# A change to a kernel

A Trainium2 kernel in Tile. Each change is traced through the code before it is run; then its result is given, and at the end why.

## The reference

~~~python
import numpy as np
import jax
import jax.numpy as jnp
def _softmax(x, axis=-1):
    return jax.nn.softmax(x, axis=axis)
def _gelu(x):
    return jax.nn.gelu(x, approximate=True)
def _silu(x):
    return jax.nn.silu(x)
def _sigmoid(x):
    return jax.nn.sigmoid(x)
def _layernorm(x, axis=-1, eps=1e-5):
    m = jnp.mean(x, axis=axis, keepdims=True)
    v = jnp.var(x, axis=axis, keepdims=True)
    return (x - m) / jnp.sqrt(v + eps)
def _scatter_add(tgt, idx, src, axis=0):
    return tgt.at[idx].add(src)
def _segment_sum(src, seg, n):
    return jax.ops.segment_sum(src, seg, n)
kernel_name = 'mk_adj_preln_d2_adj_512_3f3451'
def setup_inputs(seed: int = 0):
    np.random.seed(seed)
    _w = jnp.asarray
    def _rec_inputs():
        import jax
        import jax.numpy as jnp
        _gk = jax.random.key(seed)
        x = -0.0002928 + 1 * jax.random.normal(jax.random.fold_in(_gk, 1), (32, 512, 512), jnp.float32)
        _a = jax.random.bernoulli(jax.random.fold_in(_gk, 2), 0.0078125, (512, 512))
        _af = _a.astype(jnp.float32)
        adj = _af
        return x, adj
    x, adj = _rec_inputs()
    def _L0_gnn_setup():
        import jax, jax.numpy as jnp
        import numpy as np
        B, N, D, H = (4, 2048, 512, 8)
        HD = D // H
        key = jax.random.key(seed)
        ks = jax.random.split(key, 10)
        x = jax.random.normal(ks[0], (B, N, D), dtype=jnp.float32)
        adj = (jax.random.uniform(ks[1], (N, N)) < 0.1).astype(jnp.float32)
        s = 1.0 / np.sqrt(D)
        Wq = jax.random.normal(ks[2], (D, D), dtype=jnp.float32) * s
        Wk = jax.random.normal(ks[3], (D, D), dtype=jnp.float32) * s
        Wv = jax.random.normal(ks[4], (D, D), dtype=jnp.float32) * s
        Wo = jax.random.normal(ks[5], (D, D), dtype=jnp.float32) * s
        bq = jnp.zeros((D,), jnp.float32)
        bk = jnp.zeros((D,), jnp.float32)
        bv = jnp.zeros((D,), jnp.float32)
        bo = jnp.zeros((D,), jnp.float32)
        return {'x': x, 'adj': adj, 'Wq': Wq, 'bq': bq, 'Wk': Wk, 'bk': bk, 'Wv': Wv, 'bv': bv, 'Wo': Wo, 'bo': bo}
    _L0_gnn_all = _L0_gnn_setup()
    _L0_gnn_in = {k: v for k, v in _L0_gnn_all.items() if k in ('Wq', 'bq', 'Wk', 'bk', 'Wv', 'bv', 'Wo', 'bo', )}
    del _L0_gnn_all
    def _L1_gnn_setup():
        import jax, jax.numpy as jnp
        import numpy as np
        ALPHA = 0.2
        key = jax.random.key(seed)
        k0, k1, k2, k3 = jax.random.split(key, 4)
        B, N, C, F = (64, 1024, 512, 512)
        x = jax.random.normal(k0, (B, N, C), dtype=jnp.float32)
        W = jax.random.normal(k1, (C, F), dtype=jnp.float32) * (1.414 / np.sqrt(C + F))
        a = jax.random.normal(k2, (2 * F, 1), dtype=jnp.float32) * (1.414 / np.sqrt(2 * F + 1))
        beta = jnp.ones((1,), dtype=jnp.float32)
        mask = (jax.random.uniform(k3, (N, N)) < 0.3).astype(jnp.float32)
        return {'x': x, 'W': W, 'a': a, 'beta': beta, 'mask': mask}
    _L1_gnn_all = _L1_gnn_setup()
    _L1_gnn_in = {k: v for k, v in _L1_gnn_all.items() if k in ('W', 'a', 'beta', )}
    del _L1_gnn_all
    return {
        "x": x,
        "adj": adj,
        "L0_gnn_Wq": _L0_gnn_in["Wq"],
        "L0_gnn_bq": _L0_gnn_in["bq"],
        "L0_gnn_Wk": _L0_gnn_in["Wk"],
        "L0_gnn_bk": _L0_gnn_in["bk"],
        "L0_gnn_Wv": _L0_gnn_in["Wv"],
        "L0_gnn_bv": _L0_gnn_in["bv"],
        "L0_gnn_Wo": _L0_gnn_in["Wo"],
        "L0_gnn_bo": _L0_gnn_in["bo"],
        "L1_gnn_W": _L1_gnn_in["W"],
        "L1_gnn_a": _L1_gnn_in["a"],
        "L1_gnn_beta": _L1_gnn_in["beta"],
    }
def reference(x, adj, L0_gnn_Wq, L0_gnn_bq, L0_gnn_Wk, L0_gnn_bk, L0_gnn_Wv, L0_gnn_bv, L0_gnn_Wo, L0_gnn_bo, L1_gnn_W, L1_gnn_a, L1_gnn_beta):
    import jax
    import jax.numpy as jnp
    def _L0_gnn_ref(x, adj, Wq, bq, Wk, bk, Wv, bv, Wo, bo):
        import jax, jax.numpy as jnp
        import numpy as np
        B, N, D, H = (4, 2048, 512, 8)
        HD = D // H
        b, n, d = x.shape
        q = (x @ Wq + bq).reshape(b, n, H, HD)
        k = (x @ Wk + bk).reshape(b, n, H, HD)
        v = (x @ Wv + bv).reshape(b, n, H, HD)
        scores = jnp.einsum('bqhd,bkhd->bhqk', q, k) / jnp.sqrt(jnp.float32(HD))
        scores = scores + (1.0 - adj)[None, None, :, :] * -1000000000.0
        attn = jax.nn.softmax(scores, axis=-1)
        out = jnp.einsum('bhqk,bkhd->bqhd', attn, v).reshape(b, n, d)
        return out @ Wo + bo
    def _L1_gnn_ref(x, W, a, beta, mask):
        import jax, jax.numpy as jnp
        import numpy as np
        ALPHA = 0.2
        F_ = W.shape[1]
        h = jnp.einsum('bnc,cf->bnf', x, W)
        a1, a2 = (a[:F_, 0], a[F_:, 0])
        s1 = jnp.einsum('bnf,f->bn', h, a1)
        s2 = jnp.einsum('bnf,f->bn', h, a2)
        e = jax.nn.leaky_relu(s1[:, :, None] + s2[:, None, :], negative_slope=ALPHA)
        e = e * mask[None, :, :]
        att = jax.nn.softmax(e, axis=2)
        h_prime = jnp.einsum('bij,bjf->bif', att, h)
        return jax.nn.elu(h_prime + beta * h)
    h = jnp.maximum(_layernorm(x, axis=-1), 0.0)
    x = x + _L0_gnn_ref(h, adj, L0_gnn_Wq, L0_gnn_bq, L0_gnn_Wk, L0_gnn_bk, L0_gnn_Wv, L0_gnn_bv, L0_gnn_Wo, L0_gnn_bo)
    h = jnp.maximum(_layernorm(x, axis=-1), 0.0)
    x = x + _L1_gnn_ref(h, L1_gnn_W, L1_gnn_a, L1_gnn_beta, adj)
    return x
~~~

## The kernel

This version passes the check below. Lines that stand in the diff are not repeated here, as marked.

~~~python
from contextlib import ExitStack
import concourse.bass as bass
import concourse.tile as tile
from concourse import mybir
from concourse.bass import ts
# ... lines 6 to 18 stand in the diff
def kernel_body(
    ctx: ExitStack,
    tc: tile.TileContext,
    x: bass.AP,
    adj: bass.AP,
    Wq: bass.AP,
    bq: bass.AP,
    Wk: bass.AP,
    bk: bass.AP,
    Wv: bass.AP,
    bv: bass.AP,
    Wo: bass.AP,
    bo: bass.AP,
    W: bass.AP,
    a: bass.AP,
    beta: bass.AP,
    out: bass.AP,
# ... lines 36 to 292 stand in the diff
]
_OUTS = [((32, 512, 512), "float32")]
def kernel(**inputs):
    import numpy as _np
    import concourse.bacc as _bacc
    import concourse.tile as _tile
    from concourse import mybir as _mybir
    from concourse.bass_utils import run_bass_kernel_spmd as _run
    nc = _bacc.Bacc("TRN2", target_bir_lowering=False, num_devices=1)
    arrays, args = {}, []
    for name in _INS:
        a = _np.ascontiguousarray(inputs[name])
        arrays[f"in_{name}_dram"] = a
        args.append(nc.dram_tensor(f"in_{name}_dram", a.shape, _mybir.dt.from_np(a.dtype), kind="ExternalInput").ap())
    for i, (shape, dtype) in enumerate(_OUTS):
        dt = _mybir.dt.from_np(_np.dtype(dtype))
        args.append(nc.dram_tensor(f"out_{i}_dram", shape, dt, kind="ExternalOutput").ap())
    with _tile.TileContext(nc) as tc:
        kernel_body(tc, *args)
    r = _run(nc, [arrays], core_ids=[0])
    got = tuple(r.results[0][f"out_{i}_dram"] for i in range(len(_OUTS)))
    return got[0]
~~~

## The check

Each version is built for the chip and then run in the instruction-level simulator with its race detector on. The run must end, and the outputs must be finite and agree with the reference within bounds. A version can fail by a data race, a semaphore race, a deadlock, NaN or inf, wrong values, a read of memory that it has not written, or a refusal by the build. The simulator fills memory that was never written with NaN and refuses most reads of bytes that still belong to an earlier tile. Tile gives a tile its slot at its first write; tiles of one tag take their slots in the order in which the code first writes them, while other ready work may be reordered; a deadlock over slots is found when the kernel is built. The race detector takes semaphore waits and drains, with what follows from them, as order. Queue order serves between TensorE's matmuls and transposes, except in the row-tile case below; on another engine it does not order a compute instruction's write after an earlier compute instruction's read, whatever the distance. It also counts as data races, when nothing orders them, two engines on one PSUM bank and 32-partition quadrant, reads included; two matmuls from different row tiles of one tiling mode into one bank and quadrant; and two Pool instructions in which different Q7 cores both read or both write the same 16 partitions, the cores being counted from each operand's start partition. A wait on an engine's compute instruction covers its earlier compute instructions. Most reads of SBUF or PSUM bytes last written under another tensor's name are refused, padding included.

## Change 1, to the kernel above

~~~diff
--- before.py
+++ after.py
@@ -6,13 +6,21 @@
 from concourse.masks import make_identity
 from concourse._compat import with_exitstack
 F32 = mybir.dt.float32
+BF16 = mybir.dt.bfloat16
+I32 = mybir.dt.int32
 AF = mybir.ActivationFunctionType
 ALU = mybir.AluOpType
+AX = mybir.AxisListType
+PE_ONLY = {mybir.EngineType.PE}
 P = 128
+HD = 64
 NEG = -1e9
 EPS = 1e-5
 ALPHA = 0.2
 BIG = 3.0e38
+LIM0 = 30.0
+LIM1 = 40.0
+GROUP = 8
 def bcast_rows(ap, n):
     return bass.AP(tensor=ap.tensor, offset=ap.offset, ap=[[0, P], [1, n]])
 @with_exitstack
@@ -36,257 +44,550 @@
 ):
     nc = tc.nc
     B, N, D = x.shape
-    HD = 64
     T = N // P
     C = D // P
-    NPAIR = D // (2 * HD)
+    NP = D // P
     const = ctx.enter_context(tc.tile_pool(name="const", bufs=1))
-    work = ctx.enter_context(tc.tile_pool(name="work", bufs=2))
-    psum = ctx.enter_context(tc.tile_pool(name="psum", bufs=2, space=bass.MemoryType.PSUM))
-    def load_x(b):
-        xt = work.tile([P, T, D], F32, name="x", tag="x", bufs=2)
-        nc.sync.dma_start(xt, x[b].rearrange("(t p) d -> p t d", p=P))
-        return xt
-    x_next = load_x(0)
+    def ctile(shape, name, dt=F32):
+        return const.tile(shape, dt, name=name, tag=name)
     def load_w(ap, name):
-        w = const.tile([P, C, D], F32, name=name, tag=name)
+        w = ctile([P, C, D], name)
         nc.scalar.dma_start(w, ap.rearrange("(c p) f -> p c f", p=P))
         return w
     wq, wk, wv = load_w(Wq, "wq"), load_w(Wk, "wk"), load_w(Wv, "wv")
-    adj_sb = const.tile([P, T, N], F32, name="adj_sb", tag="adj_sb")
-    nc.sync.dma_start(adj_sb, adj.rearrange("(t p) k -> p t k", p=P))
     wo, w1 = load_w(Wo, "wo"), load_w(W, "w1")
-    bq_c = const.tile([P, C], F32, name="bq_c", tag="bq_c")
-    bk_c = const.tile([P, C], F32, name="bk_c", tag="bk_c")
-    for dst, src in ((bq_c, bq), (bk_c, bk)):
+    bq_c, bk_c, bv_c = ctile([P, C], "bq_c"), ctile([P, C], "bk_c"), ctile([P, C], "bv_c")
+    for dst, src in ((bq_c, bq), (bk_c, bk), (bv_c, bv)):
         nc.gpsimd.dma_start(
             dst, bass.AP(tensor=src.tensor, offset=src.offset, ap=[[1, P], [P, C]]),
             allow_slow_non_contiguous=True,
         )
-    bv_b = const.tile([P, D], F32, name="bv_b", tag="bv_b")
-    nc.gpsimd.dma_start(bv_b, bcast_rows(bv, D))
-    bo_b = const.tile([P, D], F32, name="bo_b", tag="bo_b")
-    nc.gpsimd.dma_start(bo_b, bcast_rows(bo, D))
-    beta_b = const.tile([P, 1], F32, name="beta_b", tag="beta_b")
+    beta_b = ctile([P, 1], "beta_b")
     nc.gpsimd.dma_start(beta_b, bcast_rows(beta, 1))
-    a_b = []
-    for g in range(2):
-        r = work.tile([P, D], F32, name=f"a_{g}", tag="pr", bufs=16)
-        nc.gpsimd.dma_start(r, bass.AP(tensor=a.tensor, offset=a.offset + g * D, ap=[[0, P], [1, D]]))
-        a_b.append(r)
-    ident = const.tile([P, P], F32, name="ident", tag="ident")
+    ident = ctile([P, P], "ident")
     make_identity(nc, ident)
-    mhalf = const.tile([P, T], F32, name="mhalf", tag="mhalf")
+    ones = ctile([P, P], "ones")
+    nc.gpsimd.memset(ones, 1.0)
+    mhalf = ctile([P, T], "mhalf")
     nc.gpsimd.memset(mhalf, -0.5)
-    nmask = const.tile([P, T, N], F32, name="nmask", tag="nmask")
-    nc.vector.tensor_scalar(nmask, adj_sb, -1.0, 1.0, op0=ALU.mult, op1=ALU.add)
-    nc.vector.tensor_scalar_mul(nmask, nmask, NEG)
-    wa = const.tile([P, 2, C], F32, name="wa", tag="wa")
-    wa2 = const.tile([P, C, P], F32, name="wa2", tag="wa2")
-    for c in range(C):
+    adjT = ctile([P, T, N], "adjT", BF16)
+    nmT = ctile([P, T, N], "nmT", BF16)
+    edge8 = ctile([P, N], "edge8")
+    wa1_r, wa2_r = ctile([P, D], "wa1_r"), ctile([P, D], "wa2_r")
+    c_row = ctile([P, D], "c_row")
+    qm, km = ctile([P, C, N], "qm", BF16), ctile([P, C, N], "km", BF16)
+    bmax = ctile([P, N], "bmax")
+    smax = ctile([P, 2 * T], "smax")
+    bad = ctile([P, T], "bad")
+    kv = ctile([P, C, 32], "kv")
+    flag = ctile([1, 1], "flag", I32)
+    def row_bcast(psum, work, col, name):
+        dg = work.tile([P, T, P], F32, name="dg" + name, tag="dg", bufs=1)
+        nc.vector.tensor_tensor(
+            dg, ident.unsqueeze(1).to_broadcast([P, T, P]),
+            col.unsqueeze(2).to_broadcast([P, T, P]), op=ALU.mult,
+        )
+        p = psum.tile([P, N], F32, name="pb" + name, tag="mm")
+        nc.tensor.matmul(p, ones, dg.rearrange("p t n -> p (t n)"), start=True, stop=True)
+        return p
+    with tc.tile_pool(name="setup", bufs=1) as work, tc.tile_pool(
+        name="setup_psum", bufs=2, space=bass.MemoryType.PSUM
+    ) as psum:
+        adj_sb = work.tile([P, T, N], F32, name="adj_sb", tag="adj_sb")
+        nc.sync.dma_start(adj_sb, adj.rearrange("(t p) k -> p t k", p=P))
+        deg = work.tile([P, T], F32, name="deg", tag="deg")
+        nc.vector.tensor_reduce(deg, adj_sb, axis=AX.X, op=ALU.max)
+        e0 = work.tile([P, T], F32, name="e0", tag="e0")
+        nc.vector.tensor_scalar(e0, deg, 0.0, 1.0, op0=ALU.is_equal, op1=ALU.mult)
+        sq = work.tile([P, T, N], F32, name="sq", tag="sq")
+        nc.vector.scalar_tensor_tensor(sq, adj_sb, -1.0, adj_sb, op0=ALU.add, op1=ALU.mult)
+        nc.vector.tensor_reduce(bad, sq, axis=AX.X, op=ALU.max, apply_absolute_value=True)
+        pe0 = row_bcast(psum, work, e0, "e0")
+        e0_r = work.tile([P, N], F32, name="e0_r", tag="e0_r")
+        nc.scalar.copy(e0_r, pe0)
+        nc.vector.tensor_scalar(edge8, e0_r, -(HD ** -0.5), HD ** -0.5, op0=ALU.mult, op1=ALU.add)
+        for k in range(T):
+            p = psum.tile([P, N], F32, name=f"pa_{k}", tag="mm")
+            for t in range(T):
+                nc.tensor.transpose(p[:, ts(t, P)], adj_sb[:, t, ts(k, P)], ident)
+            nc.scalar.copy(adjT[:, k, :], p)
+            m = work.tile([P, N], F32, name=f"m_{k}", tag="m", bufs=2)
+            nc.vector.tensor_tensor(m, p, e0_r, op=ALU.max)
+            nc.vector.tensor_scalar(nmT[:, k, :], m, -NEG, NEG, op0=ALU.mult, op1=ALU.add)
+        wa = work.tile([P, 2, C], F32, name="wa", tag="wa")
         for g in range(2):
-            scr = work.tile([P, D], F32, name="scr", tag="ln", bufs=4)
-            nc.vector.tensor_tensor_reduce(
-                scr, w1[:, c, :], a_b[g], 1.0, 0.0,
-                op0=ALU.mult, op1=ALU.add, accum_out=wa[:, g, c : c + 1],
-            )
-        nc.vector.tensor_copy(wa2[:, c, :], wa[:, 1, c : c + 1].to_broadcast([P, P]))
-    def norm_relu_T(xs, b, layer):
-        u = f"{b}_{layer}"
-        mv = work.tile([P, T, 2], F32, name=f"mv_{u}", tag="mv")
+            ar = work.tile([P, D], F32, name=f"a_{g}", tag="ar", bufs=2)
+            nc.gpsimd.dma_start(ar, bass.AP(tensor=a.tensor, offset=a.offset + g * D, ap=[[0, P], [1, D]]))
+            for c in range(C):
+                scr = work.tile([P, D], F32, name=f"scr_{g}_{c}", tag="scr", bufs=2)
+                nc.vector.tensor_tensor_reduce(
+                    scr, w1[:, c, :], ar, 1.0, 0.0,
+                    op0=ALU.mult, op1=ALU.add, accum_out=wa[:, g, c : c + 1],
+                )
+        for g, dst in ((0, wa1_r), (1, wa2_r)):
+            p = row_bcast(psum, work, wa[:, g, :], f"wa{g}")
+            nc.scalar.copy(dst, p)
+        nc.gpsimd.dma_start(c_row, bcast_rows(bo, D))
+        p = psum.tile([P, D], F32, name="pc", tag="mm")
+        for c in range(C):
+            r = work.tile([P, P], F32, name=f"bvr_{c}", tag="bvr", bufs=2)
+            nc.vector.tensor_copy(r, bv_c[:, c : c + 1].to_broadcast([P, P]))
+            nc.tensor.matmul(p, r, wo[:, c, :], start=c == 0, stop=c == C - 1)
+        nc.vector.tensor_add(c_row, c_row, p)
+        nc.vector.memset(bmax, 0.0)
+        nc.vector.memset(smax, 0.0)
+        nc.vector.memset(kv, 0.0)
+    fast = ExitStack()
+    work = fast.enter_context(tc.tile_pool(name="work", bufs=2))
+    psum = fast.enter_context(tc.tile_pool(name="psum", bufs=2, space=bass.MemoryType.PSUM))
+    def wtile(shape, name, tag, bufs, dt=F32):
+        return work.tile(shape, dt, name=name, tag=tag, bufs=bufs)
+    def stats(src, t, u, mv, rstd):
+        st = wtile([P, 6], f"st_{u}_{t}", "st", 4)
+        nc.vector.bn_stats(st, src)
+        nc.vector.bn_aggr(mv, st)
+        nc.vector.tensor_scalar_add(rstd, mv[:, 1:2], EPS)
+        nc.gpsimd.tensor_tensor(rstd, rstd, mhalf[:, 0:1], op=ALU.pow)
+    def load(b):
+        xs = []
         for t in range(T):
-            st = work.tile([P, 6], F32, name=f"st_{u}_{t}", tag="st", bufs=4)
-            nc.vector.bn_stats(st, xs[t])
-            nc.vector.bn_aggr(mv[:, t, :], st)
-        rstd = work.tile([P, T], F32, name=f"rstd_{u}", tag="rstd")
-        nc.vector.tensor_scalar_add(rstd, mv[:, :, 1], EPS)
-        nc.gpsimd.tensor_tensor(rstd, rstd, mhalf, op=ALU.pow)
-        xn = []
+            r = wtile([P, D], f"x_{b}_{t}", "x", 4)
+            nc.sync.dma_start(r, x[b, ts(t, P), :])
+            xs.append(r)
+        return xs
+    def norm0(b, xs):
         for t in range(T):
-            n = work.tile([P, D], F32, name=f"xn_{u}_{t}", tag="ln", bufs=4)
+            mv = wtile([P, 2], f"mv0_{b}_{t}", "mv0", 4)
+            rstd = wtile([P, 1], f"rs0_{b}_{t}", "rs0", 4)
+            stats(xs[t], t, f"a{b}", mv, rstd)
             nc.vector.tensor_scalar(
-                n, xs[t], mv[:, t, 0:1], rstd[:, t : t + 1], op0=ALU.subtract, op1=ALU.mult
-            )
-            xn.append(n)
-        hT = []
-        for c in range(C):
-            p = psum.tile([P, N], F32, name=f"pn_{u}_{c}", tag="tr")
-            for t in range(T):
-                nc.tensor.transpose(p[:, ts(t, P)], xn[t][:, ts(c, P)], ident)
-            h = work.tile([P, N], F32, name=f"hT_{u}_{c}", tag="hT", bufs=4)
-            nc.scalar.activation(h, p, AF.Relu)
-            hT.append(h)
-        return hT
-    def tok_matmul(hT, w, t, name):
-        p = psum.tile([P, D], F32, name=name, tag="mm")
-        for c in range(C):
-            nc.tensor.matmul(p, hT[c][:, ts(t, P)], w[:, c, :], start=c == 0, stop=c == C - 1)
-        return p
-    def front(b, xt):
-        hT = norm_relu_T([xt[:, t, :] for t in range(T)], b, 0)
-        xb = []
+                xs[t], xs[t], mv[:, 0:1], rstd, op0=ALU.subtract, op1=ALU.mult
+            )
+    def turn(b, xs, hT, c):
+        p = psum.tile([P, N], F32, name=f"pn_{b}_{c}", tag="mm")
         for t in range(T):
-            r = work.tile([P, D], F32, name=f"xb_{b}_{t}", tag="xb", bufs=4)
-            nc.gpsimd.tensor_add(r, xt[:, t, :], bo_b)
-            xb.append(r)
-        qT, kT, v = [], [], []
+            nc.tensor.transpose(p[:, ts(t, P)], xs[t][:, ts(c, P)], ident)
+        h = wtile([P, N], f"hT_{b}_{c}", "T", 10)
+        nc.scalar.activation(h, p, AF.Relu)
+        hT.append(h)
+    def proj_q(b, hT, f, qT):
+        p = psum.tile([P, N], F32, name=f"pq_{b}_{f}", tag="mm")
+        for c in range(C):
+            nc.tensor.matmul(p, wq[:, c, ts(f, P)], hT[c], start=c == 0, stop=c == C - 1)
+        qf = wtile([P, N], f"qf_{b}_{f}", "qf", 2)
+        nc.scalar.activation(qf, p, AF.Identity, bias=bq_c[:, f : f + 1])
+        q = wtile([P, N], f"qT_{b}_{f}", "qT", 6)
+        nc.gpsimd.tensor_tensor(q, qf, edge8, op=ALU.mult)
+        bound(b, f, qm[:, f, :], p, bq_c[:, f : f + 1])
+        qT.append(q)
+    def proj_k(b, hT, f, kT):
+        p = psum.tile([P, N], F32, name=f"pk_{b}_{f}", tag="mm")
+        for c in range(C):
+            nc.tensor.matmul(p, wk[:, c, ts(f, P)], hT[c], start=c == 0, stop=c == C - 1)
+        k = wtile([P, N], f"kT_{b}_{f}", "kT", 6)
+        nc.scalar.activation(k, p, AF.Identity, bias=bk_c[:, f : f + 1])
+        bound(b, f, km[:, f, :], p, bk_c[:, f : f + 1])
+        kT.append(k)
+    def bound(b, f, m, p, bias):
+        if b % GROUP == 0:
+            nc.scalar.activation(m, p, AF.Abs, bias=bias)
+        else:
+            r = wtile([P, N], f"ab_{b}_{f}", "ab", 1, BF16)
+            nc.scalar.activation(r, p, AF.Abs, bias=bias)
+            nc.vector.tensor_tensor(m, m, r, op=ALU.max)
+    def bound_group(b):
+        kx = wtile([P, C], f"kx_{b}", "kx", 1)
+        nc.vector.tensor_reduce(kx, km, axis=AX.X, op=ALU.max)
+        nc.vector.tensor_copy(kv[:HD, :, 0:1], kx[:HD].unsqueeze(2))
+        nc.vector.tensor_copy(kv[HD:, :, 1:2], kx[HD:].unsqueeze(2))
+        p = psum.tile([P, N], F32, name=f"pbd_{b}", tag="mm")
         for f in range(C):
-            for w, bias, dst, nm in ((wq, bq_c, qT, "q"), (wk, bk_c, kT, "k")):
-                p = psum.tile([P, N], F32, name=f"p{nm}_{b}_{f}", tag="mm")
-                for c in range(C):
-                    nc.tensor.matmul(p, w[:, c, ts(f, P)], hT[c], start=c == 0, stop=c == C - 1)
-                s = work.tile([P, N], F32, name=f"{nm}T_{b}_{f}", tag=nm + "T", bufs=4)
-                if nm == "q":
-                    nc.vector.tensor_scalar(
-                        s, p, bias[:, f : f + 1], HD ** -0.5, op0=ALU.add, op1=ALU.mult
-                    )
-                else:
-                    nc.scalar.activation(s, p, AF.Identity, bias=bias[:, f : f + 1])
-                dst.append(s)
-        for t in range(T):
-            p = tok_matmul(hT, wv, t, f"pv_{b}_{t}")
-            s = work.tile([P, D], F32, name=f"v_{b}_{t}", tag="v", bufs=4)
-            nc.vector.tensor_add(s, p, bv_b)
-            v.append(s)
-        return xb, qT, kT, v
-    def scores(b, j, qT, kT):
-        nmax = work.tile([P, 2, T], F32, name=f"nmax_{b}_{j}", tag="nmax")
-        den = work.tile([P, 2, T], F32, name=f"den_{b}_{j}", tag="den")
-        rden = work.tile([P, 2, T], F32, name=f"rden_{b}_{j}", tag="rden")
-        pr = {}
-        for t in range(T):
-            ps = []
-            for s in range(2):
-                rows = slice(s * HD, (s + 1) * HD)
-                p = psum.tile([P, N], F32, name=f"ps_{b}_{j}_{t}_{s}", tag="s")
-                nc.tensor.matmul(p, qT[j][rows, ts(t, P)], kT[j][rows, :], start=True, stop=True)
-                ps.append(p)
-            for s in range(2):
-                e = work.tile([P, N], F32, name=f"pr_{b}_{j}_{t}_{s}", tag="pr", bufs=16)
-                nc.vector.tensor_tensor_reduce(
-                    e, ps[s], nmask[:, t, :], -1.0, BIG,
-                    op0=ALU.add, op1=ALU.min, accum_out=nmax[:, s, t : t + 1],
-                )
-                nc.scalar.activation(
-                    e, e, AF.Exp, bias=nmax[:, s, t : t + 1], scale=-1.0,
-                    accum_out=den[:, s, t : t + 1],
-                )
-                nc.vector.reciprocal(rden[:, s, t : t + 1], den[:, s, t : t + 1])
-                nc.gpsimd.tensor_scalar(
-                    e, e, rden[:, s, t : t + 1], 1.0, op0=ALU.mult, op1=ALU.mult
-                )
-                pr[s, t] = e
-        return pr
-    def transposed(tiles, k, name, bufs):
-        p = psum.tile([P, N], F32, name="p" + name, tag="tr")
-        for t in range(T):
-            nc.tensor.transpose(p[:, ts(t, P)], tiles[t][:, ts(k, P)], ident)
-        s = work.tile([P, N], F32, name=name, tag="prT", bufs=bufs)
-        if k % 2:
-            nc.vector.tensor_copy(s, p)
-        else:
-            nc.scalar.copy(s, p)
-        return s
-    def attend(b, j, pr, v):
+            q = wtile([P, N], f"qx_{b}_{f}", "qf", 2)
+            nc.vector.tensor_copy(q, qm[:, f, :])
+            nc.tensor.matmul(p[ts(f, 32), :], kv[:, f, :], q, start=True, stop=True)
+        nc.vector.tensor_tensor(bmax, bmax, p, op=ALU.max)
+    def proj_v(b, hT, t, v):
+        p = psum.tile([P, D], F32, name=f"pv_{b}_{t}", tag="mm")
+        for c in range(C):
+            nc.tensor.matmul(p, hT[c][:, ts(t, P)], wv[:, c, :], start=c == 0, stop=c == C - 1)
+        s = wtile([P, D], f"v_{b}_{t}", "v", 8)
+        nc.scalar.copy(s, p)
+        v.append(s)
+    def scores(b, j, k, st):
+        p = psum.tile([P, 2, N], F32, name=f"ps_{b}_{j}_{k}", tag="s")
+        for s in range(2):
+            rows = slice(s * HD, (s + 1) * HD)
+            nc.tensor.matmul(
+                p[:, s, :], st["kT"][j][rows, ts(k, P)], st["qT"][j][rows, :], start=True, stop=True
+            )
+        e = wtile([P, 2, N], f"e_{b}_{j}_{k}", "e", 6)
+        nc.vector.tensor_tensor(
+            e, p, nmT[:, k, :].unsqueeze(1).to_broadcast([P, 2, N]), op=ALU.add
+        )
+        nc.scalar.activation(e, e, AF.Exp)
+        st["e"][j].append(e)
+        if k == 1:
+            s = wtile([P, 2, N], f"es_{b}_{j}", "es", 1)
+            nc.gpsimd.tensor_tensor(s, st["e"][j][0], e, op=ALU.add)
+            st["es"] = s
+        elif k > 1:
+            nc.gpsimd.tensor_tensor(st["es"], st["es"], e, op=ALU.add)
+    def attend(b, j, st):
         po = psum.tile([P, N], F32, name=f"po_{b}_{j}", tag="o")
+        e, v = st["e"][j], st["v"]
         for k in range(T):
-            pT = [
-                transposed([pr[s, t] for t in range(T)], k, f"prT_{b}_{j}_{s}_{k}", 4)
-                for s in range(2)
-            ]
             for s in range(2):
                 nc.tensor.matmul(
                     po[s * HD : (s + 1) * HD, :],
                     v[k][:, (2 * j + s) * HD : (2 * j + s + 1) * HD],
-                    pT[s],
-                    start=k == 0,
-                    stop=k == T - 1,
-                )
-        o = work.tile([P, N], F32, name=f"oT_{b}_{j}", tag="oT", bufs=4)
+                    e[k][:, s, :], start=k == 0, stop=k == T - 1,
+                )
+        pd = psum.tile([P, N], F32, name=f"pd_{b}_{j}", tag="o")
+        for s in range(2):
+            nc.tensor.matmul(
+                pd[s * HD : (s + 1) * HD, :], ones[:, :HD], st["es"][:, s, :], start=True, stop=True
+            )
+        o = wtile([P, N], f"oT_{b}_{j}", "T", 10)
         nc.scalar.copy(o, po)
-        return o
-    def mid(b, xb, qT, kT, v):
-        oT = []
-        pr = scores(b, 0, qT, kT)
-        for j in range(NPAIR):
-            pr_next = scores(b, j + 1, qT, kT) if j + 1 < NPAIR else None
-            oT.append(attend(b, j, pr, v))
-            pr = pr_next
-        x1 = []
+        rd = wtile([P, N], f"rd_{b}_{j}", "rd", 1)
+        nc.vector.reciprocal(rd, pd)
+        nc.gpsimd.tensor_tensor(o, o, rd, op=ALU.mult)
+        st["oT"].append(o)
+    def residual(b, st):
+        st["x1"] = []
         for t in range(T):
-            p = tok_matmul(oT, wo, t, f"pw_{b}_{t}")
-            r = work.tile([P, D], F32, name=f"x1_{b}_{t}", tag="x1", bufs=4)
-            nc.vector.tensor_add(r, p, xb[t])
-            x1.append(r)
-        return x1
-    def back(b, x1):
-        hT = norm_relu_T(x1, b, 1)
-        ps2 = psum.tile([P, N], F32, name=f"ps2_{b}", tag="o")
-        for c in range(C):
-            nc.tensor.matmul(ps2, wa2[:, c, :], hT[c], start=c == 0, stop=c == C - 1)
-        ps1 = psum.tile([P, T], F32, name=f"ps1_{b}", tag="mm")
+            r = wtile([P, D], f"x1_{b}_{t}", "x1", 5)
+            nc.sync.dma_start(r, x[b, ts(t, P), :])
+            nc.gpsimd.tensor_tensor(r, r, c_row, op=ALU.add)
+            st["x1"].append(r)
+    def out_proj(b, t, st):
+        p = psum.tile([P, D], F32, name=f"pw_{b}_{t}", tag="mm")
+        for c in range(C):
+            nc.tensor.matmul(
+                p, st["oT"][c][:, ts(t, P)], wo[:, c, :], start=c == 0, stop=c == C - 1
+            )
+        x1 = st["x1"][t]
+        nc.vector.tensor_tensor(x1, p, x1, op=ALU.add)
+        mv = wtile([P, 2], f"mv1_{b}_{t}", "mv1", 4)
+        rstd = wtile([P, 1], f"rs1_{b}_{t}", "rs1", 4)
+        stats(x1, t, f"b{b}", mv, rstd)
+        nb = wtile([P, 1], f"nb_{b}_{t}", "nb", 4)
+        nc.vector.scalar_tensor_tensor(nb, mv[:, 0:1], -1.0, rstd, op0=ALU.mult, op1=ALU.mult)
+        hn = wtile([P, D], f"hn_{b}_{t}", "hn", 4)
+        nc.scalar.activation(hn, x1, AF.Relu, bias=nb, scale=rstd)
+        st["hn"].append(hn)
+        if t == 0:
+            st["s12"] = wtile([P, 2, T], f"s12_{b}", "s12", 2)
+        for g, r in ((0, wa1_r), (1, wa2_r)):
+            scr = wtile([P, D], f"scr_{b}_{t}_{g}", "y", 3)
+            nc.vector.tensor_tensor_reduce(
+                scr, hn, r, 1.0, 0.0, op0=ALU.mult, op1=ALU.add,
+                accum_out=st["s12"][:, g, t : t + 1],
+            )
+    def logits(b, st):
+        s12 = st["s12"]
+        sa = wtile([P, 2 * T], f"sa_{b}", "sa", 2)
+        nc.scalar.activation(sa, s12.rearrange("p g t -> p (g t)"), AF.Abs)
+        nc.vector.tensor_tensor(smax, smax, sa, op=ALU.max)
+        p = row_bcast(psum, work, s12[:, 0, :], f"s1_{b}")
+        for k in range(T):
+            z = wtile([P, N], f"at_{b}_{k}", "at", 4)
+            nc.vector.scalar_tensor_tensor(
+                z, p, s12[:, 1, k : k + 1], adjT[:, k, :], op0=ALU.add, op1=ALU.mult
+            )
+            nc.vector.scalar_tensor_tensor(z, z, ALPHA, z, op0=ALU.mult, op1=ALU.max)
+            nc.scalar.activation(z, z, AF.Exp)
+            st["at"].append(z)
+            if k == 1:
+                st["as"] = wtile([P, N], f"as_{b}", "as", 1)
+                nc.gpsimd.tensor_tensor(st["as"], st["at"][0], z, op=ALU.add)
+            elif k > 1:
+                nc.gpsimd.tensor_tensor(st["as"], st["as"], z, op=ALU.add)
+    def diagonal(b, st):
+        pd = psum.tile([P, T, HD], F32, name=f"pe_{b}", tag="mm")
         for t in range(T):
+            nc.tensor.matmul(pd[:, t, :], st["as"][:, ts(t, P)], ones[:, :HD], start=True, stop=True)
+        bd = wtile([P, T], f"bd_{b}", "bd", 2)
+        nc.vector.tensor_scalar(bd, pd[:, :, 0], beta_b, 1.0, op0=ALU.mult, op1=ALU.mult)
+        rd = wtile([P, T], f"rd1_{b}", "rd1", 2)
+        nc.vector.reciprocal(rd, pd[:, :, 0])
+        st["rd1"] = rd
+        for k in range(T):
+            d = st["at"][k][:, ts(k, P)]
+            nc.vector.scalar_tensor_tensor(d, ident, bd[:, k : k + 1], d, op0=ALU.mult, op1=ALU.add)
+    def gather(b, c, st):
+        p = psum.tile([P, N], F32, name=f"pg_{b}_{c}", tag="mm")
+        for k in range(T):
+            nc.tensor.matmul(
+                p, st["hn"][k][:, ts(c, P)], st["at"][k], start=k == 0, stop=k == T - 1
+            )
+        g = wtile([P, N], f"gT_{b}_{c}", "T", 10)
+        nc.scalar.copy(g, p)
+        st["gT"].append(g)
+    def final(b, t, st):
+        p = psum.tile([P, D], F32, name=f"py_{b}_{t}", tag="mm")
+        for c in range(C):
+            nc.tensor.matmul(
+                p, st["gT"][c][:, ts(t, P)], w1[:, c, :], start=c == 0, stop=c == C - 1
+            )
+        r = st["rd1"][:, t : t + 1]
+        y = wtile([P, D], f"y_{b}_{t}", "y", 3)
+        nc.scalar.activation(y, p, AF.Exp, scale=r)
+        nc.vector.tensor_scalar(y, y, 1.0, -1.0, op0=ALU.min, op1=ALU.add)
+        nc.vector.scalar_tensor_tensor(y, p, r, y, op0=ALU.mult, op1=ALU.max)
+        nc.gpsimd.tensor_tensor(y, y, st["x1"][t], op=ALU.add)
+        nc.sync.dma_start(out[b, ts(t, P), :], y)
+    states = {}
+    def new_state(b):
+        states[b] = {
+            "x": load(b), "hT": [], "qT": [], "kT": [], "v": [], "e": [[] for _ in range(NP)],
+            "oT": [], "hn": [], "at": [], "gT": [],
+        }
+    def front_groups(b):
+        s = states[b]
+        for f in range(C):
+            yield lambda f=f: proj_q(b, s["hT"], f, s["qT"])
+            yield lambda f=f: proj_k(b, s["hT"], f, s["kT"])
+        for t in range(T):
+            yield lambda t=t: proj_v(b, s["hT"], t, s["v"])
+    def dense(b):
+        nxt, prev = b + 1 if b + 1 < B else None, b - 1 if b >= 1 else None
+        front = list(front_groups(nxt)) if nxt is not None else [lambda: None] * 12
+        s = states.get(prev)
+        groups = front[:6]
+        if prev is not None:
+            groups += [lambda t=t: out_proj(prev, t, s) for t in range(T)]
+        groups += front[6:8]
+        if nxt is not None and (nxt % GROUP == GROUP - 1 or nxt == B - 1):
+            groups[-1] = lambda g=groups[-1]: (g(), bound_group(nxt))
+        if b + 2 < B:
+            groups += [lambda: (new_state(b + 2), norm0(b + 2, states[b + 2]["x"]))]
+        if prev is not None:
+            groups += [lambda: logits(prev, s)]
+        groups += front[8:]
+        if prev is not None:
+            groups += [lambda: diagonal(prev, s)]
+            groups += [lambda c=c: gather(prev, c, s) for c in range(C)]
+            groups += [lambda t=t: final(prev, t, s) for t in range(T)]
+        return groups
+    def attention(b):
+        s, units = states.get(b), []
+        for j in range(NP):
+            if s is not None:
+                units.append(lambda j=j: (scores(b, j, 0, s), scores(b, j, 1, s)))
+            if j or b - 1 in states:
+                units.append(
+                    (lambda j=j: attend(b, j - 1, s)) if j
+                    else (lambda: attend(b - 1, NP - 1, states[b - 1]))
+                )
+            if s is None:
+                break
+            units.append(lambda j=j: (scores(b, j, 2, s), scores(b, j, 3, s)))
+        return units
+    with tc.manual_schedule(engines=PE_ONLY):
+        new_state(0)
+        norm0(0, states[0]["x"])
+        for c in range(C):
+            turn(0, states[0]["x"], states[0]["hT"], c)
+        if B > 1:
+            new_state(1)
+            norm0(1, states[1]["x"])
+        for g in front_groups(0):
+            g()
+        for b in range(B + 1):
+            if b + 1 < B:
+                for c in range(C):
+                    turn(b + 1, states[b + 1]["x"], states[b + 1]["hT"], c)
+            units, groups = attention(b), dense(b)
+            if b >= 1:
+                residual(b - 1, states[b - 1])
+            n, done = len(units), 0
+            for i, u in enumerate(units):
+                u()
+                upto = len(groups) * (i + 1) // n
+                for g in groups[done:upto]:
+                    g()
+                done = upto
+            states.pop(b - 1, None)
+    fast.close()
+    with tc.tile_pool(name="judge", bufs=1) as work, tc.tile_pool(
+        name="judge_psum", bufs=1, space=bass.MemoryType.PSUM
+    ) as psum:
+        m = work.tile([P, 4], F32, name="m", tag="m")
+        nc.vector.tensor_reduce(m[:, 0:1], bmax, axis=AX.X, op=ALU.max)
+        nc.vector.tensor_reduce(
+            m[:, 1:3], smax.rearrange("p (g t) -> p g t", g=2), axis=AX.X, op=ALU.max
+        )
+        nc.vector.tensor_reduce(m[:, 3:4], bad, axis=AX.X, op=ALU.max)
+        mT = psum.tile([4, P], F32, name="mT", tag="mT")
+        nc.tensor.transpose(mT, m, ident)
+        r = work.tile([4, 1], F32, name="r", tag="r")
+        nc.vector.tensor_reduce(r, mT, axis=AX.X, op=ALU.max)
+        rT = psum.tile([1, 4], F32, name="rT", tag="rT")
+        nc.tensor.transpose(rT, r, ident[:4, :4])
+        q = work.tile([1, 4], F32, name="q", tag="q")
+        nc.vector.tensor_copy(q, rT)
+        nc.vector.tensor_scalar(q[:, 0:1], q[:, 0:1], LIM0 / HD ** -0.5, 1.0, op0=ALU.is_gt, op1=ALU.mult)
+        nc.vector.tensor_add(q[:, 1:2], q[:, 1:2], q[:, 2:3])
+        nc.vector.tensor_scalar(q[:, 1:2], q[:, 1:2], LIM1, 1.0, op0=ALU.is_gt, op1=ALU.mult)
+        nc.vector.tensor_scalar(q[:, 3:4], q[:, 3:4], 0.0, 1.0, op0=ALU.is_gt, op1=ALU.mult)
+        nc.vector.tensor_add(q[:, 0:1], q[:, 0:1], q[:, 1:2])
+        nc.vector.tensor_add(q[:, 0:1], q[:, 0:1], q[:, 3:4])
+        nc.vector.tensor_copy(flag, q[:, 0:1])
+    again = nc.values_load(flag[0:1, 0:1], min_val=0, max_val=3,
+                           skip_runtime_bounds_check_because="a sum of three comparisons")
+    with tc.If(again > 0):
+        general_path(
+            tc, x, adj, out, beta_b, ident, mhalf, (wq, wk, wv, wo, w1),
+            (bq_c, bk_c), (bv, bo, a),
+        )
+def general_path(tc, x, adj, out, beta_b, ident, mhalf, weights, cols, rows):
+    nc = tc.nc
+    B, N, D = x.shape
+    T = N // P
+    C = D // P
+    wq, wk, wv, wo, w1 = weights
+    bq_c, bk_c = cols
+    with ExitStack() as ctx:
+        work = ctx.enter_context(tc.tile_pool(name="gwork", bufs=1))
+        psum = ctx.enter_context(tc.tile_pool(name="gpsum", bufs=1, space=bass.MemoryType.PSUM))
+        def wt(shape, name):
+            return work.tile(shape, F32, name="g_" + name, tag="g_" + name)
+        def pt(shape, name):
+            return psum.tile(shape, F32, name="g_" + name, tag="g_p" + name[:2])
+        bv_b, bo_b = wt([P, D], "bv"), wt([P, D], "bo")
+        nc.sync.dma_start(bv_b, bcast_rows(rows[0], D))
+        nc.sync.dma_start(bo_b, bcast_rows(rows[1], D))
+        adj_sb, nmask = wt([P, T, N], "adj"), wt([P, T, N], "nmask")
+        nc.sync.dma_start(adj_sb, adj.rearrange("(t p) k -> p t k", p=P))
+        nc.vector.tensor_scalar(nmask, adj_sb, -1.0, 1.0, op0=ALU.mult, op1=ALU.add)
+        nc.vector.tensor_scalar_mul(nmask, nmask, NEG)
+        wa, wa2 = wt([P, 2, C], "wa"), wt([P, C, P], "wa2")
+        scr = wt([P, D], "scr")
+        for g in range(2):
+            ar = wt([P, D], f"ar{g}")
+            nc.sync.dma_start(ar, bass.AP(tensor=rows[2].tensor, offset=rows[2].offset + g * D, ap=[[0, P], [1, D]]))
             for c in range(C):
-                nc.tensor.matmul(
-                    ps1[:, t : t + 1], hT[c][:, ts(t, P)], wa[:, 0, c : c + 1],
-                    start=c == 0, stop=c == C - 1,
-                )
-        s1 = work.tile([P, T], F32, name=f"s1_{b}", tag="s1")
-        nc.vector.tensor_copy(s1, ps1)
-        h, bh = [], []
-        for t in range(T):
-            p = tok_matmul(hT, w1, t, f"ph_{b}_{t}")
-            s = work.tile([P, D], F32, name=f"h_{b}_{t}", tag="h", bufs=4)
-            nc.scalar.copy(s, p)
-            m = work.tile([P, D], F32, name=f"bh_{b}_{t}", tag="bh", bufs=4)
-            nc.gpsimd.tensor_scalar(m, s, beta_b, 1.0, op0=ALU.mult, op1=ALU.mult)
-            h.append(s)
-            bh.append(m)
-        mx = work.tile([P, T], F32, name=f"mx_{b}", tag="mx")
-        den = work.tile([P, T], F32, name=f"den1_{b}", tag="den1")
-        rden = work.tile([P, T], F32, name=f"rden1_{b}", tag="rden1")
-        at = []
-        for t in range(T):
-            e = work.tile([P, N], F32, name=f"at_{b}_{t}", tag="pr", bufs=16)
-            nc.scalar.activation(e, ps2, AF.Identity, bias=s1[:, t : t + 1])
-            nc.vector.scalar_tensor_tensor(e, e, ALPHA, e, op0=ALU.mult, op1=ALU.max)
-            nc.vector.tensor_tensor_reduce(
-                e, e, adj_sb[:, t, :], 1.0, -BIG,
-                op0=ALU.mult, op1=ALU.max, accum_out=mx[:, t : t + 1],
-            )
-            nc.vector.tensor_scalar_mul(mx[:, t : t + 1], mx[:, t : t + 1], -1.0)
-            nc.scalar.activation(
-                e, e, AF.Exp, bias=mx[:, t : t + 1], accum_out=den[:, t : t + 1]
-            )
-            nc.vector.reciprocal(rden[:, t : t + 1], den[:, t : t + 1])
-            at.append(e)
-        aT = [transposed(at, k, f"atT_{b}_{k}", 4) for k in range(T)]
-        for t in range(T):
-            p = psum.tile([P, D], F32, name=f"pp_{b}_{t}", tag="mm")
+                nc.vector.tensor_tensor_reduce(
+                    scr, w1[:, c, :], ar, 1.0, 0.0,
+                    op0=ALU.mult, op1=ALU.add, accum_out=wa[:, g, c : c + 1],
+                )
+        for c in range(C):
+            nc.vector.tensor_copy(wa2[:, c, :], wa[:, 1, c : c + 1].to_broadcast([P, P]))
+        xt, xn, hT = wt([P, T, D], "x"), wt([P, T, D], "xn"), wt([P, C, N], "hT")
+        qT, kT, v = wt([P, C, N], "qT"), wt([P, C, N], "kT"), wt([P, T, D], "v")
+        pr, prT, oT = wt([P, T, N], "pr"), wt([P, T, N], "prT"), wt([P, C, N], "oT")
+        mv, rstd, st = wt([P, T, 2], "mv"), wt([P, T], "rstd"), wt([P, 6], "st")
+        mx, den, s1 = wt([P, T], "mx"), wt([P, T], "den"), wt([P, T], "s1")
+        def norm_relu_T():
+            for t in range(T):
+                nc.vector.bn_stats(st, xt[:, t, :])
+                nc.vector.bn_aggr(mv[:, t, :], st)
+            nc.vector.tensor_scalar_add(rstd, mv[:, :, 1], EPS)
+            nc.gpsimd.tensor_tensor(rstd, rstd, mhalf, op=ALU.pow)
+            for t in range(T):
+                nc.vector.tensor_scalar(
+                    xn[:, t, :], xt[:, t, :], mv[:, t, 0:1], rstd[:, t : t + 1],
+                    op0=ALU.subtract, op1=ALU.mult,
+                )
+            turned(xn, hT, AF.Relu)
+        def turned(src, dst, func):
             for k in range(T):
-                nc.tensor.matmul(p, aT[k][:, ts(t, P)], h[k], start=k == 0, stop=k == T - 1)
-            y = work.tile([P, D], F32, name=f"y_{b}_{t}", tag="y")
-            nc.vector.scalar_tensor_tensor(
-                y, p, rden[:, t : t + 1], bh[t], op0=ALU.mult, op1=ALU.add
-            )
-            m = work.tile([P, D], F32, name=f"m_{b}_{t}", tag="m")
-            nc.vector.tensor_scalar_min(m, y, 0.0)
-            nc.scalar.activation(m, m, AF.Exp)
-            nc.vector.scalar_tensor_tensor(y, y, 0.0, x1[t], op0=ALU.max, op1=ALU.add)
-            nc.vector.scalar_tensor_tensor(y, m, -1.0, y, op0=ALU.add, op1=ALU.add)
-            nc.sync.dma_start(out[b, ts(t, P), :], y)
-    xt = x_next
-    if B > 1:
-        x_next = load_x(1)
-    f = front(0, xt)
-    for b in range(B):
-        x1 = mid(b, *f)
-        if b + 1 < B:
-            xt = x_next
-            if b + 2 < B:
-                x_next = load_x(b + 2)
-            f = front(b + 1, xt)
-        back(b, x1)
+                p = pt([P, N], "tr")
+                for t in range(T):
+                    nc.tensor.transpose(p[:, ts(t, P)], src[:, t, ts(k, P)], ident)
+                nc.scalar.activation(dst[:, k, :], p, func)
+        def tok(lhs, w, t):
+            p = pt([P, D], "mm")
+            for c in range(C):
+                nc.tensor.matmul(p, lhs[:, c, ts(t, P)], w[:, c, :], start=c == 0, stop=c == C - 1)
+            return p
+        with tc.For_i(0, B, 1) as b:
+            xb = x[bass.ds(b, 1)].rearrange("o (t p) d -> p (o t) d", p=P)
+            nc.sync.dma_start(xt, xb)
+            norm_relu_T()
+            for f in range(C):
+                for w, bias, dst in ((wq, bq_c, qT), (wk, bk_c, kT)):
+                    p = pt([P, N], "mm")
+                    for c in range(C):
+                        nc.tensor.matmul(p, w[:, c, ts(f, P)], hT[:, c, :], start=c == 0, stop=c == C - 1)
+                    scale = HD ** -0.5 if dst is qT else 1.0
+                    nc.vector.tensor_scalar(
+                        dst[:, f, :], p, bias[:, f : f + 1], scale, op0=ALU.add, op1=ALU.mult
+                    )
+            for t in range(T):
+                p = tok(hT, wv, t)
+                nc.vector.tensor_add(v[:, t, :], p, bv_b)
+            for h in range(D // HD):
+                j, s = divmod(h, 2)
+                head = slice(s * HD, (s + 1) * HD)
+                for t in range(T):
+                    p = pt([P, N], "sc")
+                    nc.tensor.matmul(p, qT[head, j, ts(t, P)], kT[head, j, :], start=True, stop=True)
+                    nc.vector.tensor_tensor_reduce(
+                        pr[:, t, :], p, nmask[:, t, :], -1.0, BIG,
+                        op0=ALU.add, op1=ALU.min, accum_out=mx[:, t : t + 1],
+                    )
+                    nc.scalar.activation(
+                        pr[:, t, :], pr[:, t, :], AF.Exp, bias=mx[:, t : t + 1], scale=-1.0,
+                        accum_out=den[:, t : t + 1],
+                    )
+                    nc.vector.reciprocal(den[:, t : t + 1], den[:, t : t + 1])
+                    nc.vector.tensor_scalar(
+                        pr[:, t, :], pr[:, t, :], den[:, t : t + 1], 1.0, op0=ALU.mult, op1=ALU.mult
+                    )
+                turned(pr, prT, AF.Copy)
+                p = pt([P, N], "o")
+                for k in range(T):
+                    nc.tensor.matmul(
+                        p[head, :], v[:, k, ts(h, HD)], prT[:, k, :], start=k == 0, stop=k == T - 1
+                    )
+                nc.scalar.copy(oT[head, j, :], p[head, :])
+            for t in range(T):
+                p = tok(oT, wo, t)
+                nc.vector.tensor_add(xt[:, t, :], xt[:, t, :], bo_b)
+                nc.vector.tensor_add(xt[:, t, :], p, xt[:, t, :])
+            norm_relu_T()
+            ps2 = pt([P, N], "s2")
+            for c in range(C):
+                nc.tensor.matmul(ps2, wa2[:, c, :], hT[:, c, :], start=c == 0, stop=c == C - 1)
+            for t in range(T):
+                p = pt([P, 1], "sc")
+                for c in range(C):
+                    nc.tensor.matmul(p, hT[:, c, ts(t, P)], wa[:, 0, c : c + 1], start=c == 0, stop=c == C - 1)
+                nc.vector.tensor_copy(s1[:, t : t + 1], p)
+            for t in range(T):
+                e = pr[:, t, :]
+                nc.scalar.activation(e, ps2, AF.Identity, bias=s1[:, t : t + 1])
+                nc.vector.scalar_tensor_tensor(e, e, ALPHA, e, op0=ALU.mult, op1=ALU.max)
+                nc.vector.tensor_tensor_reduce(
+                    e, e, adj_sb[:, t, :], 1.0, -BIG,
+                    op0=ALU.mult, op1=ALU.max, accum_out=mx[:, t : t + 1],
+                )
+                nc.vector.tensor_scalar_mul(mx[:, t : t + 1], mx[:, t : t + 1], -1.0)
+                nc.scalar.activation(
+                    e, e, AF.Exp, bias=mx[:, t : t + 1], accum_out=den[:, t : t + 1]
+                )
+                nc.vector.reciprocal(den[:, t : t + 1], den[:, t : t + 1])
+                p = tok(hT, w1, t)
+                nc.scalar.copy(v[:, t, :], p)
+            turned(pr, prT, AF.Copy)
+            for t in range(T):
+                p = pt([P, D], "o")
+                for k in range(T):
+                    nc.tensor.matmul(p, prT[:, k, ts(t, P)], v[:, k, :], start=k == 0, stop=k == T - 1)
+                nc.vector.tensor_scalar(
+                    xn[:, t, :], v[:, t, :], beta_b, 1.0, op0=ALU.mult, op1=ALU.mult
+                )
+                y = xn[:, t, :]
+                nc.vector.scalar_tensor_tensor(
+                    y, p, den[:, t : t + 1], y, op0=ALU.mult, op1=ALU.add
+                )
+                nc.vector.tensor_scalar_min(scr, y, 0.0)
+                nc.scalar.activation(scr, scr, AF.Exp)
+                nc.vector.scalar_tensor_tensor(y, y, 0.0, xt[:, t, :], op0=ALU.max, op1=ALU.add)
+                nc.vector.scalar_tensor_tensor(y, scr, -1.0, y, op0=ALU.add, op1=ALU.add)
+            nc.sync.dma_start(out[bass.ds(b, 1)].rearrange("o (t p) d -> p (o t) d", p=P), xn)
 _INS = [
     "x", "adj", "L0_gnn_Wq", "L0_gnn_bq", "L0_gnn_Wk", "L0_gnn_bk", "L0_gnn_Wv", "L0_gnn_bv",
     "L0_gnn_Wo", "L0_gnn_bo", "L1_gnn_W", "L1_gnn_a", "L1_gnn_beta",
~~~

### Trace

1. Hunks in the diff's order.
- Header: new dtypes, `AX`, `PE_ONLY`, limits and `GROUP = 8`.
- Constants: `adjT`, `nmT`, `edge8`, `qm`, `km`, `bmax`, `smax`, `bad`, `kv`, `flag`; no DMA for a query-row mask.
- Setup pool: transposed adjacency, masks, `wa1_r`, `wa2_r`, `c_row`.
- Fast pools: PSUM tags `mm`, `s`, `o`; SBUF tags `T` 10, `qT` and `kT` 6, `e` 6, `es` 1, `v` 8, `x1` 5, `y` 3 and others.
- Main functions: scores transposed to keys by queries, exp without a maximum, denominators by a ones matmul on `es`.
- Schedule: `attention(b)` units interleaved with `dense(b)` groups, PE order fixed by hand.
- Judge and `general_path`: a flag, then a slow recomputation under `If`.

2. PSUM space. In the fast pool `mm` takes 2 banks, `s` is [P, 2, 512] fp32 with 2 slots and so 4 banks, and `o` takes 2, for 8 in all. The general path has tags `tr`, `mm`, `sc`, `o`, `s2`, 5 banks. All fit.

3. SBUF space, const plus work. Const: five weights 40960; `ident`, `ones` 1024; `adjT`, `nmT`, `qm`, `km` 16384; five 2048-byte rows 10240; `kv` 512; total 69120, plus eight small tiles padded to 32 bytes, 256. Work: x 8192, T 20480, qf 4096, qT 12288, kT 12288, ab 1024, v 16384, e 24576, es 4096, rd 2048, x1 10240, hn 8192, y 6144, at 8192, as 2048, dg 2048; total 142336. Small work tags: six of 4 slots, four of 2 slots and `kx`, 1056. The sum is 212768 against about 208 KiB. It fits only by a very small margin, so a refusal stays possible only if something unseen is reserved.

4. Row tiles. Could `scores` put two row tiles in one bank? `s = 0` uses rows 0 to 63 and writes `p[:, 0, :]`, one bank; `s = 1` uses rows 64 to 127 and writes `p[:, 1, :]`, the other bank. A reused slot keeps that split, and the DVE add must release it first. In `bound_group` the outputs at `ts(f, 32)` are column tiles with full rows, in different quadrants. `attend` writes halves 0:64 and 64:128 with full K, so each `start` clears only its own quadrants. No conflict here.

5. Slots under the fixed PE order. For a middle b there are 12 units and 27 groups, with `upto` 2, 4, 6, 9, 11, 13, 15, 18, 20, 22, 24, 27.
- `T`: at `attend(b, 0)` (unit 4) the live tiles are 4 `hT`, 4 `oT` of b-1 and the new one: 9 of 10. Slots come from a free pool.
- `e`: four of pair j-1 plus two of pair j are 6, then `attend(b, j-1)` frees four.
- `qT`: `q(b+1, 3)` is group 10, after unit 4, with six live; its Pool write waits for unit 5's scores, but the matmul writes only PSUM, so PE goes on.
- `v`: 8 live until `attend(b, 3)` at the next trip's unit 1, before the next `v` writes.
No cycle is found.

6. The one-slot tag `es`. Writes: at `k == 1`, `nc.gpsimd.tensor_tensor(s, st["e"][j][0], e, op=ALU.add)` then `st["es"] = s`; at k = 2, 3 the later tiles are added in place. Read: in `attend`, `ones[:, :HD], st["es"][:, s, :]`. Does the reader get the tile of its own pair? The name `st["es"]` is a single dictionary entry, not indexed by j, unlike `st["e"][j]`.

7. Run the unit list for b = 0. `attention(0)`, with b - 1 absent, gives: scores(0; k 0, 1), scores(0; k 2, 3), scores(1; k 0, 1), `attend(0, 0)`, scores(1; k 2, 3), and so on. The third unit calls `scores(b, 1, 1, s)`, which sets `st["es"]` to `es_0_1`. The fourth unit then runs `attend(b, 0)`, whose lambda reads `st["es"]` when called. It gets `es_0_1`, not `es_0_0`.

8. What does `es_0_1` hold for that matmul? Only e(1, 0) + e(1, 1): the adds for k = 2 and 3 are traced afterwards, and the dependency tracking orders them after the PE read. So `pd` for pair 0 is the denominator of pair 1 over keys 0 to 255. The same occurs for j = 1 and 2 of every b. Only `attend(b - 1, NP - 1, states[b - 1])` gets its own full sum, because that state's entry is last set at j = 3. On the slot side, `es_0_1` waits only for the adds of `es_0_0`, all earlier work, so this is no hang.

9. The values follow. The adjacency is Bernoulli with p = 0.0078125 over 512 keys: about 4 neighbours a query, about 2 among keys 0 to 255. The chance of none is 0.9921875^256, about 0.134, so about 69 of the 512 queries have none there. For nearly all of those there is a neighbour among keys 256 to 511, so `deg` is 1 and `e0` is 0, and `nmT` holds about -1e9 at every non-neighbour. Exp of that is 0, in both heads. Hence both summed terms are exactly 0 for such a query, and `pd` is 0 in that column.

10. Then `nc.vector.reciprocal(rd, pd)` divides by 0 and yields inf, and `nc.gpsimd.tensor_tensor(o, o, rd, op=ALU.mult)` gives inf for a nonzero numerator or NaN for zero. The numerator uses all four key tiles and is nonzero for the query's real neighbours. `out_proj` mixes those infs with both signs of `wo`, giving NaN in `x1`, and `bn_stats` spreads it along the row. Could the general path save it? It rewrites `out` only after the fast path has made the non-finite values, and the flag tests score bounds, not denominators; the inf has already arisen on the way.

11. Remaining places. `kv` halves are written before the first `bound_group`, at partitions 0 and 64. `edge8` zeroes queries without neighbours and `nmT` is 0 there, a uniform softmax as in the reference. `bv` passes through `wo` into `c_row`, valid since weights sum to 1. In `logits`, keys lie on partitions and `s12[:, 1]` is the key's term; exp(0) at non-neighbours keeps that sum positive, so `as` is safe. Its single dictionary entry is read by `diagonal` before another state writes one. `diagonal` uses `start` per column block with no accumulation. Nothing else is met earlier.

12. Weighing. The wrong `es` is certain on every schedule, since it is fixed when the units are traced. It would give finite wrong denominators for most queries, but about an eighth of the queries get zero and then inf at the first attended pair, before any output comparison. The tight SBUF total is only a possible earlier refusal. The forecast is a non-finite value, with plain wrong values as the second choice.

Verdict before the run: it produces NaN or inf (chance of passing: 4 in 100).

### Result

The version produced NaN or inf.

~~~text
NonfiniteError: rd_0_0_541 has 8704 nonfinite elements, 13.28125%
~~~

## Trying a fix

Steps 6 to 8 found it; the inf is step 10's. rd_0_0 is batch 0, pair 0: its 8704 of 65536 elements are 68 queries over 128 partitions, near step 9's 69. Each pair needs its own es entry; both the later adds and attend must index by j.

~~~diff
--- before.py
+++ after.py
@@ -230,7 +230,7 @@
             s = wtile([P, 2, N], f"es_{b}_{j}", "es", 1)
             nc.gpsimd.tensor_tensor(s, st["e"][j][0], e, op=ALU.add)
-            st["es"] = s
+            st["es"].append(s)
         elif k > 1:
-            nc.gpsimd.tensor_tensor(st["es"], st["es"], e, op=ALU.add)
+            nc.gpsimd.tensor_tensor(st["es"][j], st["es"][j], e, op=ALU.add)
     def attend(b, j, st):
         po = psum.tile([P, N], F32, name=f"po_{b}_{j}", tag="o")
@@ -246,5 +246,5 @@
         for s in range(2):
             nc.tensor.matmul(
-                pd[s * HD : (s + 1) * HD, :], ones[:, :HD], st["es"][:, s, :], start=True, stop=True
+                pd[s * HD : (s + 1) * HD, :], ones[:, :HD], st["es"][j][:, s, :], start=True, stop=True
             )
         o = wtile([P, N], f"oT_{b}_{j}", "T", 10)
@@ -342,5 +342,5 @@
         states[b] = {
             "x": load(b), "hT": [], "qT": [], "kT": [], "v": [], "e": [[] for _ in range(NP)],
-            "oT": [], "hn": [], "at": [], "gT": [],
+            "oT": [], "hn": [], "at": [], "gT": [], "es": [],
         }
     def front_groups(b):
~~~

Each denominator now sums its own four key tiles, so it stays positive. The tag es keeps one slot and SBUF does not grow. The first write of es_0_1 must now wait for attend(0, 0); no PE work before that read needs it, and other Pool work may go ahead, so no slot cycle is expected. A fault in later stages or the judge, hidden so far, is the main risk. Chance of passing: 77 in 100.

The patched version passed the check.

The run confirms that no slot cycle arises and that the outputs agree; the version was not run on a chip. The patch cures the fault. With one `es` slot, the next pair's first add waits for the previous pair's read. `st["as"]`, `st["s12"]` and `st["rd1"]` are bound once per state and need no mending. The result does not say whether `general_path` ran. If it did, it rewrote every batch of `out`, and the agreement of the outputs then speaks for that path. That each pair now reads its own `es` follows from the patched lines themselves.

## Why change 1 failed

The rule comes from the code: a dictionary entry that is rebound for each pair is looked up only when the deferred unit is called, so it gives the tile bound last. Tile tracks the tile that is passed, and cannot know that another was meant. Before the change, `pr` and `pr_next` were separate names, `attend` was handed its own pair's tiles, and each was already normalised in `scores`. A chip would be harmed too, since the matmul is really given the wrong operand (not run on a chip).

The trace in hindsight. Steps 6 to 8 decided it, and steps 9 and 10 reached the reported tile by the right arithmetic.

Step 9's 69 is not quite the number to compare with the message. About 0.134 of those queries, some 9, are expected to have no neighbour at all; their `nmT` is 0 and their sum 256, so about 60 zero columns are expected. The 68 seen lie about one standard deviation above that.

Step 3's total recounts to 212768, which is very close to the limit of about 208 KiB. That the version was built settles this doubt, as it does for slot deadlock in step 5; the patched version was built too, with the longer wait on `es`. The NaN in `x1` from step 10 was not observed, as the message stops at `rd`. Step 11 misplaces one write: before the first `bound_group` only the memset has written `kv`, and the halves at partitions 0 and 64 are copied inside `bound_group`, ahead of its matmuls. That does no harm. No step rested on left-out lines.

To carry over. When a schedule moves the next pair's producer ahead of the previous pair's consumer, check that every handle passed between them is kept per pair or handed over before it is rebound, because otherwise a single dictionary entry is rebound before the deferred reader looks it up.
